# A change to a kernel

A Trainium2 kernel in raw Bass. Each change is traced through the code before it is run; then its result is given, and at the end why.

## The inputs

From the reference program:

~~~python
kernel_name = 'mk_seq_postln_d1_jaxref_r8_d5901f'
_drawn_inputs = setup_inputs
def setup_inputs(seed: int=0):
    np.random.seed(seed)
    _w = jnp.asarray
    def _L0_attn_setup():
        import jax, jax.numpy as jnp
        import numpy as np
        import math
        B, T, C = (2, 256, 256)
        NH, L = (16, 128)
        key = jax.random.key(seed)
        ks = jax.random.split(key, 7)
        s = 0.02
        return {'x': jax.random.normal(ks[0], (B, T, C), dtype=jnp.float32), 'W_lat': jax.random.normal(ks[1], (C, L), dtype=jnp.float32) * s, 'b_lat': jnp.zeros((L,), dtype=jnp.float32), 'W_d': jax.random.normal(ks[2], (C, NH * L), dtype=jnp.float32) * s, 'b_d': jnp.zeros((NH * L,), dtype=jnp.float32), 'W_proj': jax.random.normal(ks[3], (NH * L, C), dtype=jnp.float32) * s, 'b_proj': jnp.zeros((C,), dtype=jnp.float32)}
    _L0_attn_in = _L0_attn_setup()
    def _L0_ffn_setup():
        import jax, jax.numpy as jnp
        import numpy as np
        B, S, D, DFF = (4, 512, 256, 1024)
        CAPACITY_FACTOR = 0.5
        K = int(CAPACITY_FACTOR * S)
        key = jax.random.key(seed)
        ks = jax.random.split(key, 5)
        hidden_states = jax.random.normal(ks[0], (B, S, D), dtype=jnp.float32)
        router_weight = jax.random.normal(ks[1], (D,), dtype=jnp.float32) * 0.02
        router_bias = jnp.zeros((1,), dtype=jnp.float32)
        w1 = jax.random.normal(ks[2], (D, DFF), dtype=jnp.float32) * (1.0 / np.sqrt(D))
        b1 = jnp.zeros((DFF,), dtype=jnp.float32)
        w2 = jax.random.normal(ks[3], (DFF, D), dtype=jnp.float32) * (1.0 / np.sqrt(DFF))
        b2 = jnp.zeros((D,), dtype=jnp.float32)
        return {'hidden_states': hidden_states, 'router_weight': router_weight, 'router_bias': router_bias, 'w1': w1, 'b1': b1, 'w2': w2, 'b2': b2}
    _L0_ffn_in = _L0_ffn_setup()
    _d = {'L0_attn_x': _L0_attn_in['x'], 'L0_attn_W_lat': _L0_attn_in['W_lat'], 'L0_attn_b_lat': _L0_attn_in['b_lat'], 'L0_attn_W_d': _L0_attn_in['W_d'], 'L0_attn_b_d': _L0_attn_in['b_d'], 'L0_attn_W_proj': _L0_attn_in['W_proj'], 'L0_attn_b_proj': _L0_attn_in['b_proj'], 'L0_ffn_router_weight': _L0_ffn_in['router_weight'], 'L0_ffn_router_bias': _L0_ffn_in['router_bias'], 'L0_ffn_w1': _L0_ffn_in['w1'], 'L0_ffn_b1': _L0_ffn_in['b1'], 'L0_ffn_w2': _L0_ffn_in['w2'], 'L0_ffn_b2': _L0_ffn_in['b2']}
    _x0 = _d['L0_attn_x']
    _d['L0_attn_x'] = jax.random.normal(jax.random.fold_in(jax.random.key(seed), 1), (2, 512, 256), dtype=_x0.dtype)
    del _x0
    return _d
def setup_inputs(seed=0):
    import zlib
    import numpy as np
    out = dict(_drawn_inputs(seed))
    spreads = {'L0_attn_b_lat': (0.0, 0.1),
     'L0_attn_b_d': (0.0, 2.0),
     'L0_attn_b_proj': (0.0, 0.1),
     'L0_ffn_b1': (0.0, 0.596),
     'L0_ffn_b2': (0.0, 0.411)}
    factors = {'L0_attn_W_d': 6.639}
    for name, (base, spread) in spreads.items():
        noise = np.random.default_rng([zlib.crc32(name.encode()), seed]).standard_normal(out[name].shape)
        drawn = base * np.exp(spread * noise) if base else spread * noise
        out[name] = jnp.asarray(drawn.astype(out[name].dtype))
    for name, factor in factors.items():
        out[name] = (out[name] * factor).astype(out[name].dtype)
    return out
~~~

## The kernel

This version passes the check below. Parts that the changes do not touch are left out, as marked.

~~~python
import math
from contextlib import ExitStack
import concourse.bass as bass
from concourse import mybir
F32 = mybir.dt.float32
F32R = mybir.dt.float32r
U32 = mybir.dt.uint32
BF16 = mybir.dt.bfloat16
ACT = mybir.ActivationFunctionType
ALU = mybir.AluOpType
P = 128
BATCH, SEQ, DIM = 2, 512, 256
HEADS, LAT = 16, 128
FFN = 1024
KEEP = SEQ // 2
TILES = SEQ // P
CH = DIM // P
FCH = FFN // P
RCH = KEEP // P
UNITS = BATCH * HEADS
# ... lines 21 to 23 left out
P_OFF = [P * (j * (j + 1) // 2) for j in range(TILES)]
# ... lines 25 to 27 left out
def mk_layer_kernel(nc, x, W_lat, b_lat, W_d, b_d, W_proj, b_proj, router_w, router_b,
                    w1, b1, w2, b2, out):
    with ExitStack() as top:
        def sb(name, shape, dt=F32, stack=top):
            return stack.enter_context(nc.sbuf_tensor(name, shape, dt))
        def sem(name):
            return top.enter_context(nc.semaphore(name))
# ... lines 35 to 57 left out
        b2_all = sb("b2_all", [P, DIM])
        rw_all = sb("rw_all", [P, DIM])
        rb_all = sb("rb_all", [P, 1])
        zero = sb("zero", [P, 512])
# ... lines 62 to 79 left out
        rank = sb("rank", [P, TILES])
# ... lines 81 to 85 left out
        bank = [top.enter_context(nc.psum_tensor(f"bank{i}", [P, 512], F32)) for i in range(6)]
        ps_s3, ps_s2, ps_s10, ps_t0, ps_t1, ps_y = bank
        ps_q = ps_s3
        ps_out = top.enter_context(nc.psum_tensor("ps_out", [P, TILES, DIM], F32))
        def sems(name):
            return [sem(f"{name}{b}") for b in range(BATCH)]
# ... lines 92 to 94 left out
        still_filled, filled, ident_done, ident_r_done, consts = (
# ... lines 96 to 109 left out
        scores_ready, negmax_done, exp_done, rinv_done = (
            sem(n) for n in ("scores_ready", "negmax_done", "exp_done", "rinv_done"))
        norm_act, norm_dve = sem("norm_act"), sem("norm_dve")
        pt_ready, pt_last_done, pt_hi_done, pt_lo_done = (
            sem(n) for n in ("pt_ready", "pt_last_done", "pt_hi_done", "pt_lo_done"))
        y_ready, y_hi_done, y_lo_done = sem("y_ready"), sem("y_hi_done"), sem("y_lo_done")
        proj_done, proj_half, out_taken = sem("proj_done"), sem("proj_half"), sem("out_taken")
        stats_done, aggr_done, var_done, rstd_done, ln_done = (
            sems(n) for n in ("stats_done", "aggr_done", "var_done", "rstd_done", "ln_done"))
        dots_done, dots_scaled_done, score_done, score_turned, score_row_done = (
            sems(n) for n in ("dots_done", "dots_scaled_done", "score_done", "score_turned", "score_row_done"))
        lost_done = sems("lost_done")
        compared, rank_ready, rank_done, rank_no_done = (
            sems(n) for n in ("compared", "rank_ready", "rank_done", "rank_no_done"))
# ... lines 124 to 131 stand in the diff
        net_ready = sems("net_ready")
        minus_mean_done, squares_done, last_var_done = (
            sem(n) for n in ("minus_mean_done", "squares_done", "last_var_done"))
        sum_done, stored, routed = sems("sum_done"), sems("stored"), sems("routed")
        def wait(eng, s, value):
            if not isinstance(value, int) or value > 0:
                eng.wait_ge(s, value)
        att = ExitStack()
# ... lines 140 to 150 left out
        wd_raw = [sb(f"wd_raw{s}", [P, CH, LAT], F32, att) for s in range(2)]
        wd_hi = [sb(f"wd_hi{s}", [P, CH, LAT], F32R, att) for s in range(2)]
        wd_lo = [sb(f"wd_lo{s}", [P, CH, LAT], F32R, att) for s in range(2)]
        wp_raw = [sb(f"wp_raw{s}", [P, DIM], F32, att) for s in range(2)]
        wp_hi = [sb(f"wp_hi{s}", [P, DIM], F32R, att) for s in range(2)]
        wp_lo = [sb(f"wp_lo{s}", [P, DIM], F32R, att) for s in range(2)]
        qT_first = [sb(f"qT_first{s}", [P, P], F32, att) for s in range(2)]
# ... lines 158 to 163 stand in the diff
        prob_words = [sb(f"prob_words{s}", [P, P_COLS], F32R, att) for s in range(2)]
        pT_last = sb("pT_last", [P, P], F32, att)
        pT_hi, pT_lo = sb("pT_hi", [P, PT_COLS], F32R, att), sb("pT_lo", [P, PT_COLS], F32R, att)
        att.close()
        xs_hi = sb("xs_hi", [P, BATCH, CH, KEEP], F32R)
        xs_lo = sb("xs_lo", [P, BATCH, CH, KEEP], F32R)
        hid = sb("hid", [P, FCH, KEEP])
        gelu_first = sb("gelu_first", [P, 1])
        hid_hi = sb("hid_hi", [P, BATCH, FCH, KEEP], F32R)
        hid_lo = sb("hid_lo", [P, BATCH, FCH, KEEP], F32R)
        def p_tile(s, j):
            return probs[s][:, P_OFF[j]:P_OFF[j] + (j + 1) * P]
        score_bank = {3: ps_s3[:, :], 2: ps_s2[:, 0:3 * P], 1: ps_s10[:, 2 * P:4 * P], 0: ps_s10[:, 0:P]}
# ... lines 177 to 182 stand in the diff
            def live(self, k):
                return 0 <= self.fixed + k < UNITS
            def batch(self, k):
# ... lines 186 to 202 left out
                            body(Period(i * 2 + q, q, i))
                p = first + 2 * times
        WAKING, AWAKE = 6, 3
# ... lines 206 to 212 stand in the diff
            return x1[:, b * TILES:(b + 1) * TILES, :]
        hidden_banks = [[ps_s10, ps_s2, ps_s3], [ps_s10, ps_s2, ps_s3, ps_y]]
        def hidden_bank(b, f):
            return hidden_banks[b][f % len(hidden_banks[b])][:, 0:KEEP]
        def net_bank(b, r):
            return (ps_t0, ps_t1)[r][:, 0:DIM] if b else ps_out[:, 2 * r, :]
        def chosen_bank(c):
            return (ps_s3, ps_s2)[c][:, 0:KEEP]
        def picked_words(b, r, a, n):
            return picked[:, b, r, a:a + n].bitcast(F32)
        def gate(b, r):
            return picked_words(b, r, GATE, 1)
# ... lines 225 to 282 left out
        def _(pe):
            def product(dst, left, right, first=True, last=True, check=False):
                (lh, ll), (rh, rl) = left, right
                pe.matmul(dst, lh, rh, start=first, stop=False, skip_group_check=check)
                pe.matmul(dst, lh, rl, start=False, stop=False, skip_group_check=check)
                return pe.matmul(dst, ll, rh, start=False, stop=last, skip_group_check=check)
            def turn_x(b):
                for half in range(2):
                    pe.wait_ge(x_in[b][half], 16)
                    for c in range(CH):
# ... lines 293 to 295 left out
                        for j in range(2 * half, 2 * half + 2):
                            last = pe.transpose(dst[:, j * P:(j + 1) * P],
# ... lines 298 to 300 left out
            def project_k(b):
# ... lines 302 to 305 left out
                for c in range(CH):
                    pe.wait_ge(x_split, CH * b + c + 1)
                    last = product(ps_kT, (wlat_hi[:, c, :], wlat_lo[:, c, :]),
                                   (xT_hi[b][:, c, :], xT_lo[b][:, c, :]), c == 0, c == CH - 1)
                last.then_inc(kT_ready, 1)
            def turn_k(b):
# ... lines 312 to 314 left out
                for j in range(TILES):
                    last = pe.transpose(ps_k[:, j * P:(j + 1) * P], kT[b][:, j * P:(j + 1) * P], ident[:, :])
# ... lines 317 to 329 left out
            for c in range(CH):
                last = product(ps_q[:, :], (wd_hi[0][:, c, :], wd_lo[0][:, c, :]),
# ... lines 332 to 336 left out
            def scores(at, js):
# ... lines 338 to 341 left out
                for j in js:
# ... lines 343 to 349 left out
                    if j:
                        last = product(dst, (qT_hi[s][:, t], qT_lo[s][:, t]), (kT_hi[b][:, 0:n], kT_lo[b][:, 0:n]))
                    else:
                        wait(pe, q_first_done, p + 1)
                        last = pe.matmul(dst, qT_first[s][:, :], kT[b][:, 0:P], start=True, stop=True)
                    if j != 1:
                        last.then_inc(scores_ready, 1)
            def turn(at, n):
                p, s = at.p, at.place(-1)
                tiles, dst, _, _ = turns[n]
                if n == 0:
                    wait(pe, norm_act, p)
                    wait(pe, norm_dve, p * 3)
                wait(pe, pt_lo_done, p * 3 - (3, 4, 2)[n])
                if n == 1 and at.fixed - 1 in (AT_TURN, AT_RANK):
                    pe.wait_ge({AT_TURN: score_row_done, AT_RANK: rank_done}[at.fixed - 1][0], 1)
                if at.fixed == 1 and n < CH:
                    pe.wait_ge(x_split, CH + n + 1)
                if at.fixed == 1:
                    pe.wait_ge(ident_r_done, 1)
                a = 0
                for i in tiles:
                    for j in range(i, TILES):
                        last = pe.transpose(dst[:, a:a + P].bitcast(F32R), prob_words[s][:, P_OFF[j] + i * P:P_OFF[j] + (i + 1) * P], ident_r[:, :])
                        a += P
                last.then_inc(pt_ready, 1)
            def queries(at):
                b, s = at.batch(1), at.place(1)
                wait(pe, wd_split, at.p + 2)
                wait(pe, negmax_done, at.p * 4 + 1)
                for c in range(CH):
                    last = product(ps_q[:, :], (wd_hi[s][:, c, :], wd_lo[s][:, c, :]),
                                   (xT_hi[b][:, c, :], xT_lo[b][:, c, :]), c == 0, c == CH - 1)
# ... lines 383 to 388 stand in the diff
                if head == 0:
                    if b:
                        pe.wait_ge(out_taken, 2 * b)
                    else:
                        pe.wait_ge(k_split, BATCH)
                        pe.wait_ge(kT_done, BATCH)
# ... lines 395 to 401 stand in the diff
                last.then_inc(proj_done, 1)
            def values(at):
                p, b = at.p, at.batch(-1)
                if at.fixed - 1 == b * HEADS:
# ... lines 406 to 411 stand in the diff
                    t = slice(PT_OFF[i], PT_OFF[i] + n)
                    product(ps_y[:, SEQ - n:], (k_hi[b][:, i, :], k_lo[b][:, i, :]),
                            (pT_hi[:, t], pT_lo[:, t]), i == 0, False)
                wait(pe, pt_last_done, p)
                pe.matmul(ps_y[:, SEQ - P:], k_last[b][:, :], pT_last[:, :], start=False, stop=True).then_inc(y_ready, 1)
            def turn_scores(b, dst):
                pe.wait_ge(score_done[b], 1)
                for j in range(TILES):
                    last = pe.transpose(dst[:, j * P:(j + 1) * P], score[:, b, j:j + 1].to_broadcast([P, P]), ident[:, :])
                last.then_inc(score_turned[b], 1)
            def rank_cols(b, dst):
                pe.wait_ge(compared[b], TILES)
                for j in range(TILES):
                    for i in range(j + 1):
                        last = pe.matmul(dst[:, j:j + 1], beats[:, i, j * P:(j + 1) * P], ones_bf[:, 0:1],
                                         start=(i == 0), stop=(i == j))
# ... lines 428 to 437 stand in the diff
                pe.wait_ge(gelu_done[0], FCH)
                for j in range(TILES):
                    pe.wait_ge(x1_split[j // 2], 1)
                    pe.wait_ge(sel_done, j + 1)
                    for c in range(CH):
# ... lines 443 to 445 left out
                        last = pe.matmul(chosen_bank(c), x1_lo[:, j, cs], sel[:, j, :], start=False,
                                         stop=(j == TILES - 1), skip_group_check=True)
                        if j == TILES - 1:
                            last.then_inc(gathered[1], 1)
            def hidden(b, fs):
                for f in fs:
                    if f == 0:
                        if b:
                            pe.wait_ge(gelu_done[0], FCH)
                        else:
                            pe.wait_ge(wf_split, len(WF_PERIODS))
                            pe.wait_ge(negmax_done, 4 * UNITS)
                    if f >= len(hidden_banks[b]):
                        pe.wait_ge(gelu_done[b], f - len(hidden_banks[b]) + 1)
                    for c in range(CH):
                        if f == 0:
                            pe.wait_ge(xs_split[b], c + 1)
                        w = slice(c * FFN + f * P, c * FFN + (f + 1) * P)
                        last = product(hidden_bank(b, f), (wf_hi[:, w], wf_lo[:, w]),
                                       (xs_hi[:, b, c, :], xs_lo[:, b, c, :]), c == 0, c == CH - 1)
                    last.then_inc(hid_ready[b], 1)
            def net_out(b, r, fs=range(FCH)):
                for f in fs:
                    if r == 0:
                        if f == 0:
                            if b:
                                pe.wait_ge(rank_done[1], 1)
                            else:
                                pe.wait_ge(out_taken, 2 * BATCH)
                        pe.wait_ge(hid_split[b], f + 1)
                    w = slice(W2_AT + f * DIM, W2_AT + (f + 1) * DIM)
                    t = slice(r * P, (r + 1) * P)
                    last = product(net_bank(b, r), (hid_hi[:, b, f, t], hid_lo[:, b, f, t]),
                                   (wf_hi[:, w], wf_lo[:, w]), f == 0, f == FCH - 1)
                    if f == FCH - 1:
                        last.then_inc(net_ready[b], 1)
            def period(at):
                if at.live(0):
                    scores(at, (3, 2))
# ... lines 485 to 494 stand in the diff
                    queries(at)
                if at.live(1):
                    if at.live(-1):
                        turn(at, 2)
                    if at.fixed == 0:
# ... lines 500 to 518 stand in the diff
                    turn_scores(0, ps_t1)
# ... lines 520 to 532 stand in the diff
        @block.scalar
        def _(act):
            def split_queries(k, place, head):
                wait(act, q_ready, k + 1)
                wait(act, scores_ready, k * 3 - 3)
# ... lines 538 to 560 left out
            def exps(at, js):
                s = at.place(0)
                for j in js:
                    wait(act, negmax_done, at.p * 4 + 4 - j)
                    act.activation(p_tile(s, j), p_tile(s, j), ACT.Exp, bias=negmax[:, s, j:j + 1],
                                   scale=-1.0, accum_out=sums[:, s, j:j + 1]).then_inc(exp_done, 1)
            def turned(at, n):
                wait(act, pt_ready, at.p * 3 - 2 + n)
                if n == 2:
                    act.copy(pT_last[:, :], ps_t0[:, 0:P]).then_inc(pt_last_done, 1)
                act.copy(pT_hi[:, turns[n][3]], turns[n][2]).then_inc(pt_hi_done, 1)
            def period(at):
# ... lines 573 to 580 stand in the diff
                    k_high(1)
                if at.live(-1):
# ... lines 583 to 603 stand in the diff
                    act.mul(p_tile(at.place(0), 3), p_tile(at.place(0), 3),
                            rinv[:, at.place(0), 3:4]).then_inc(norm_act, 1)
                if at.fixed == 0:
                    kT_high(1)
            def x1_high(half):
                act.wait_ge(ln_done[1], 2 * half + 2)
                act.copy(x1_hi[:, 2 * half:2 * half + 2, :],
                         x1[:, TILES + 2 * half:TILES + 2 * half + 2, :]).then_inc(x1_hi_done, 1)
            def row_of_scores(b, src):
                act.wait_ge(score_turned[b], 1)
                if b == 0:
                    act.copy(score_row[:, :], src[:, :]).then_inc(score_row_done[b], 1)
                act.activation(half_tanh[:, b, :], score[:, b, :], ACT.Tanh, bias=0.0, scale=0.5).then_inc(tanh_done[b], 1)
            def gelu(b, f):
                act.wait_ge(hid_ready[b], f + 1)
                if b:
                    act.wait_ge(hid_split[0], f + 1)
                act.activation(hid[:, f, :], hidden_bank(b, f), ACT.Gelu_apprx_tanh,
                               bias=bias_cols[:, B_ONE + f:B_ONE + f + 1], scale=1.0).then_inc(gelu_done[b], 1)
# ... lines 623 to 630 stand in the diff
                hidden_high(b, FCH - 1)
            def chosen():
                for c in range(CH):
# ... lines 634 to 646 stand in the diff
                               scale=-float(DIM), accum_out=squares[:, r:r + 1]).then_inc(squares_done, 1)
        @block.vector
        def _(dve):
            def queries_low(k, place, head):
                wait(dve, q_hi_done, k + 1)
                dve.scalar_tensor_tensor(qT_lo[place][:, P:], ps_q[:, P:], bias_cols[:, bass.ds(head, 1)],
                                         qT_hi[place][:, P:].bitcast(F32), ALU.add, ALU.subtract).then_inc(q_lo_done, 1)
            dve.memset(still[:, :], 0.0).then_inc(still_filled, 1)
            def x_low(b, c):
                dve.wait_ge(x_hi_done, CH * b + c + 1)
                dve.tensor_tensor(xT_lo[b][:, c, :], (ps_t0, ps_t1)[c][:, :],
                                  xT_hi[b][:, c, :].bitcast(F32), ALU.subtract).then_inc(x_split, 1)
# ... lines 659 to 684 left out
            def maxima(at, js):
                s = at.place(0)
                for j in js:
                    dve.tensor_tensor_reduce(p_tile(s, j), score_bank[j], mask_row[:, (TILES - 1 - j) * P:],
                                             -SCALE, -MASKED, ALU.add, ALU.min,
                                             accum_out=negmax[:, s, j:j + 1]).then_inc(negmax_done, 1)
            def turned(at, n):
                wait(dve, pt_hi_done, at.p * 3 - 2 + n)
                _, _, src, dst = turns[n]
                dve.tensor_tensor(pT_lo[:, dst], src, pT_hi[:, dst].bitcast(F32), ALU.subtract).then_inc(pt_lo_done, 1)
            def period(at):
                p = at.p
                if at.fixed - 1 == AT_RANK:
                    ranks(0, ps_t1)
                if at.live(0):
# ... lines 700 to 706 stand in the diff
                if at.fixed == 1:
                    k_low(1)
                if at.fixed == AT_STATS:
                    take_out(0, 1)
                if at.live(0):
                    wait(dve, scores_ready, p * 3 + 2)
                if at.live(-1):
                    turned(at, 0)
                if at.live(0):
                    maxima(at, (2,))
# ... lines 717 to 722 stand in the diff
                    x_low(1, 1)
                    k_low(0)
# ... lines 725 to 735 stand in the diff
                    turned(at, 2)
                s = at.place(0)
                if at.live(0):
                    wait(dve, exp_done, p * 4 + 4)
# ... lines 740 to 742 left out
                if at.live(0):
                    wait(dve, rinv_done, p + 1)
                    for j in (2, 1, 0):
                        dve.tensor_scalar(p_tile(s, j), p_tile(s, j), rinv[:, s, j:j + 1], None,
                                          ALU.mult).then_inc(norm_dve, 1)
                last_piece(at)
            def middle_piece(at):
# ... lines 750 to 765 left out
                if at.fixed == AT_RANK:
                    layernorm_apply(0, 0, (2,))
                if at.fixed == AT_PUSH:
                    layernorm_stats(0, 1, (0,))
                if at.fixed == AT_REST:
                    layernorm_stats(0, 1, (2,))
                if at.fixed == AT_REST_2:
# ... lines 773 to 780 stand in the diff
                if at.fixed == AT_STATS:
                    layernorm_stats(0, 0, (0, 1))
                if at.fixed == AT_STATS_2:
                    layernorm_stats(0, 0, (3,))
                    aggregate(0, 0, (0, 1))
# ... lines 786 to 791 left out
                if at.fixed == AT_COMPARE:
                    compare(0, (1,))
                    gates(0)
# ... lines 795 to 797 left out
                if at.fixed == AT_RANK:
                    layernorm_apply(0, 0, (3,))
                if at.fixed == AT_PUSH:
# ... lines 801 to 810 stand in the diff
                t = slice(b * TILES + 2 * half, b * TILES + 2 * half + 2)
                dve.tensor_tensor(x1[:, t, :], ps_out[:, 2 * half:2 * half + 2, :], x1[:, t, :],
                                  ALU.add).then_inc(out_taken, 1)
            def rows_of(b, which, j):
                return z[:, b, j, :] if which == 2 else x1[:, b * TILES + j, :]
            def layernorm_stats(b, which, tiles):
                for j in tiles:
                    if which == 0:
                        dve.wait_ge(out_taken, 2 * b + j // 2 + 1)
                    elif which == 1:
                        dve.wait_ge(ln_done[b], j + 1)
                    else:
                        dve.wait_ge(sum_done[b], j + 1)
                    dve.bn_stats(st[:, which * BATCH + b, j, :], rows_of(b, which, j)).then_inc(stats_done[b], 1)
            def aggregate(b, which, tiles):
                k = which * BATCH + b
                for j in tiles:
                    dve.wait_ge(stats_done[b], which * TILES + j + 1)
                    dve.bn_aggr(mv[:, k, j, :], st[:, k, j, :]).then_inc(aggr_done[b], 1)
            def variance(b, which, half):
                k = which * BATCH + b
                dve.wait_ge(aggr_done[b], which * TILES + 2 * half + 2)
                t = slice(2 * half, 2 * half + 2)
                if which:
                    dve.tensor_scalar(ve[:, k, t], mv[:, k, t, 1], EPS, None, ALU.add).then_inc(var_done[b], 1)
                else:
                    dve.tensor_scalar(ve[:, k, t], mv[:, k, t, 1], EPS, 0.25, ALU.add, ALU.mult).then_inc(var_done[b], 1)
            def layernorm_apply(b, which, tiles):
                k = which * BATCH + b
                dve.wait_ge(rstd_done[b], 2 * which + tiles[-1] // 2 + 1)
                if which == 0:
                    dve.wait_ge(dots_done[b], tiles[-1] + 1)
                for j in tiles:
                    r = rows_of(b, which, j)
                    dst = z_all[:, b * TILES + j, :] if which == 1 else r
                    dve.tensor_scalar(dst, r, mv[:, k, j, 0:1], rstd[:, k, j:j + 1],
                                      ALU.subtract, ALU.mult).then_inc(ln_done[b], 1)
# ... lines 848 to 874 left out
            def losses(b):
                dve.wait_ge(compared[b], TILES)
                dve.tensor_tensor(lost[:, b, :], behind[:, :], won[:, b, :], ALU.subtract).then_inc(lost_done[b], 1)
            def ranks(b, src):
# ... lines 879 to 881 left out
                dve.tensor_tensor(dst, src[:, 0:TILES], lost[:, b, :], ALU.add).then_inc(rank_done[b], 1)
            def select(tiles):
                dve.wait_ge(rank_done[1], 1)
                for j in tiles:
# ... lines 886 to 891 stand in the diff
                dve.tensor_scalar(x1_row[:, b * TILES:(b + 1) * TILES, GATE], half_tanh[:, b, :], 0.5, 0.5,
                                  ALU.mult, ALU.add).then_inc(gate_done[b], 1)
            def chosen_low():
                for c in range(CH):
                    dve.wait_ge(xs_hi_done[1], c + 1)
                    dve.scalar_tensor_tensor(xs_lo[:, 1, c, :], chosen_bank(c), 0.5, xs_hi[:, 1, c, :].bitcast(F32),
                                             ALU.mult, ALU.subtract).then_inc(xs_split[1], 1)
            def add_up(b, r):
                dve.wait_ge(z_begun[b], r + 1)
                dve.wait_ge(net_ready[b], r + 1)
                dve.scalar_tensor_tensor(z[:, b, r, :], net_bank(b, r), gate(b, r), z[:, b, r, :], ALU.mult, ALU.add,
                                         accum_out=z_sum[:, b, r:r + 1]).then_inc(sum_done[b], 1)
            periods(dve, period)
            for half in range(2):
                take_out(1, half)
                layernorm_stats(1, 0, (2 * half, 2 * half + 1))
                aggregate(1, 0, (2 * half, 2 * half + 1))
                variance(1, 0, half)
            router_dots(1, range(TILES))
            router_scores(1)
# ... lines 912 to 964 stand in the diff
        def _(pool):
            def split(hi, lo, src, hi_done, split_done, number):
                nothing = zero[0:src.shape[0], 0:src.free_size()]
                if len(src.shape) == 3:
                    nothing = nothing.rearrange("p (a c) -> p a c", a=src.shape[1])
                pool.tensor_tensor(hi, src, nothing, ALU.add).then_inc(hi_done, 1)
                wait(pool, hi_done, number + 1)
                pool.tensor_tensor(lo, src, hi.bitcast(F32), ALU.subtract).then_inc(split_done, 1)
            def split_wd(unit, place, use):
                wait(pool, wd_in[place], (use + 1) * 16)
                wait(pool, q_ready, unit - 1)
# ... lines 976 to 987 left out
            last = mask_row[:, SEQ - P:]
# ... lines 989 to 992 left out
            def period(at):
# ... lines 994 to 1004 left out
                if at.fixed == 13:
# ... lines 1006 to 1010 left out
                    pool.iota(behind[:, :], pattern=[[-P, TILES]], base=SEQ - 1, channel_multiplier=-1,
                              allow_small_or_imprecise_dtypes=True).then_inc(consts, 1)
                    pool.memset(minus_half[:, :], -0.5).then_inc(consts, 1)
# ... lines 1014 to 1020 left out
                if at.fixed == AT_VARIANCE:
                    for half in range(2):
# ... lines 1023 to 1033 stand in the diff
                pool.wait_ge(rows_in, 64)
                pool.tensor_tensor(x1_of(b), x_nat[:, b * TILES:(b + 1) * TILES, :],
                                   bproj_all[:, :].unsqueeze(1).broadcast_to([P, TILES, DIM]),
                                   ALU.add).then_inc(x1_started, 1)
            def inverse_deviation(b, which, half):
                k = which * BATCH + b
                t = slice(2 * half, 2 * half + 2)
                pool.wait_ge(consts, CONSTS)
                pool.wait_ge(var_done[b], 2 * which + half + 1)
                pool.tensor_tensor(rstd[:, k, t], ve[:, k, t], minus_half[:, t], ALU.pow).then_inc(rstd_done[b], 1)
            def x1_low(half):
                t = slice(2 * half, 2 * half + 2)
                pool.wait_ge(x1_hi_done, half + 1)
                pool.tensor_tensor(x1_lo[:, t, :], x1[:, TILES + 2 * half:TILES + 2 * half + 2, :],
                                   x1_hi[:, t, :].bitcast(F32), ALU.subtract).then_inc(x1_split[half], 1)
            def push(b):
                pool.wait_ge((rank_no_done if b else rank_done)[b], 1)
                pool.wait_ge(gate_done[b], 1)
                pool.wait_ge(consts, CONSTS)
                for j in range(TILES):
# ... lines 1054 to 1067 stand in the diff
                pool.indirect_dma_start(out.rearrange("b s d -> (b s) d"),
                                        bass.IndirectOffsetOnAxis(ap=picked[:, b, r, ROW_NO:ROW_NO + 1].bitcast(U32), axis=0),
                                        z[:, b, r, :], None).then_inc(routed[b], 16)
            def hidden_low(f):
                pool.wait_ge(hid_hi_done[0], f + 1)
                pool.tensor_tensor(hid_lo[:, 0, f, :], hid[:, f, :], hid_hi[:, 0, f, :].bitcast(F32),
                                   ALU.subtract).then_inc(hid_split[0], 1)
            periods(pool, period)
            for f in range(FCH):
                if f in (6, 7):
                    inverse_deviation(1, 0, f - 6)
                hidden_low(f)
            x1_low(0)
# ... lines 1081 to 1087 stand in the diff
            for r in range(RCH):
                pool.wait_ge(last_var_done, r + 1)
                pool.tensor_tensor(rstd[:, 2 * BATCH + 1, r:r + 1], ve[:, 2 * BATCH + 1, r:r + 1],
# ... lines 1091 to 1110 left out
~~~

## The check

Each version is built for the chip and then run in the instruction-level simulator with its race detector on. The run must end, and the outputs must be finite and agree with the reference within bounds. A version can fail by a data race, a semaphore race, a deadlock, NaN or inf, wrong values, a read of memory that it has not written, or a refusal by the build. The simulator fills memory that was never written with NaN and refuses most reads of bytes that still belong to an earlier tile.

## Change 1, to the kernel above

~~~diff
--- before.py
+++ after.py
@@ -124,8 +124,8 @@
         sel_done = sem("sel_done")
         tanh_done, gate_done = sems("tanh_done"), sems("gate_done")
         x1_hi_done, x1_split = sem("x1_hi_done"), [sem(f"x1_split_{half}") for half in range(2)]
-        pushed, picked_in, b2_gated, z_begun = (
-            sems(n) for n in ("pushed", "picked_in", "b2_gated", "z_begun"))
+        pushed, picked_in, z_begun = (sems(n) for n in ("pushed", "picked_in", "z_begun"))
+        b2_gated = sem("b2_gated")
         gathered, xs_hi_done, xs_split = sems("gathered"), sems("xs_hi_done"), sems("xs_split")
         hid_ready, gelu_done, hid_hi_done, hid_split = (
             sems(n) for n in ("hid_ready", "gelu_done", "hid_hi_done", "hid_split"))
@@ -158,6 +158,7 @@
         qT_hi = [sb(f"qT_hi{s}", [P, SEQ], F32R, att) for s in range(2)]
         qT_lo = [sb(f"qT_lo{s}", [P, SEQ], F32R, att) for s in range(2)]
         yT_hi, yT_lo = sb("yT_hi", [P, SEQ], F32R, att), sb("yT_lo", [P, SEQ], F32R, att)
+        last_yT_hi, last_yT_lo = sb("last_yT_hi", [P, SEQ], F32R, att), sb("last_yT_lo", [P, SEQ], F32R, att)
         words = ExitStack()
         probs = [sb(f"probs{s}", [P, P_COLS], F32, words) for s in range(2)]
         words.close()
@@ -177,6 +178,8 @@
         turns = [([0], ps_t0, ps_t0[:, :], slice(PT_OFF[0], PT_OFF[0] + 4 * P)),
                  ([1], ps_t1, ps_t1[:, 0:3 * P], slice(PT_OFF[1], PT_OFF[1] + 3 * P)),
                  ([3, 2], ps_t0, ps_t0[:, P:3 * P], slice(PT_OFF[2], PT_OFF[2] + 2 * P))]
+        def yT_of(at):
+            return (last_yT_hi, last_yT_lo) if at.fixed == UNITS + 1 else (yT_hi, yT_lo)
         class Period:
             def __init__(self, p, fixed, turn):
                 self.p, self.fixed, self.turn = p, fixed, turn
@@ -206,7 +209,7 @@
         CONSTS = 6
         AT_OUT = HEADS + 1
         (AT_STATS, AT_STATS_2, AT_VARIANCE, AT_DOTS, AT_SCORE, AT_TURN, AT_COMPARE, AT_COMPARE_2, AT_RANK,
-         AT_PUSH, AT_REST, AT_REST_2, AT_REST_3, AT_PICKED) = range(AT_OUT + 1, AT_OUT + 15)
+         AT_PUSH, AT_REST, AT_REST_2, AT_PICKED) = range(AT_OUT + 1, AT_OUT + 14)
         WF_PERIODS = range(13, 29)
         WF_PART = WF_COLS // len(WF_PERIODS)
         def x1_of(b):
@@ -383,6 +386,7 @@
                 last.then_inc(q_ready, 1)
             def project(at):
                 b, s = at.batch(-2), at.place(-2)
+                y_hi, y_lo = yT_of(at)
                 head = at.fixed - 2 - b * HEADS
                 wait(pe, wp_split, at.p - 1)
                 wait(pe, y_lo_done, at.p - 1)
@@ -395,7 +399,7 @@
                         pe.wait_ge(kT_split, BATCH)
                 for j in range(TILES):
                     t = slice(j * P, (j + 1) * P)
-                    last = product(ps_out[:, j, :], (yT_hi[:, t], yT_lo[:, t]), (wp_hi[s][:, :], wp_lo[s][:, :]),
+                    last = product(ps_out[:, j, :], (y_hi[:, t], y_lo[:, t]), (wp_hi[s][:, :], wp_lo[s][:, :]),
                                    head == 0 and j % 2 == 0, head == HEADS - 1, True)
                     if j == 1 and at.fixed == LAST - 1:
                         last.then_inc(proj_half, 1)
@@ -406,6 +410,8 @@
                     pe.wait_ge(k_split, b + 1)
                     pe.wait_ge(k_last_done, b + 1)
                 wait(pe, y_lo_done, p - 1)
+                if at.fixed == AT_PICKED:
+                    pe.wait_ge(xs_split[0], CH)
                 for i in range(TILES - 1):
                     wait(pe, pt_lo_done, p * 3 - 2 + i)
                     n = (TILES - i) * P
@@ -428,10 +434,10 @@
                 last.then_inc(rank_ready[b], 1)
             def turn_picked():
                 pe.wait_ge(picked_in[0], 16)
-                pe.wait_ge(negmax_done, (UNITS - 1) * 4 + 1)
+                pe.wait_ge(y_lo_done, AT_PICKED - 1)
                 for c in range(CH):
                     for r in range(RCH):
-                        last = pe.transpose(ps_s3[:, c * KEEP + r * P:c * KEEP + (r + 1) * P].bitcast(F32R),
+                        last = pe.transpose(ps_y[:, c * KEEP + r * P:c * KEEP + (r + 1) * P].bitcast(F32R),
                                             picked[:, 0, r, c * P:(c + 1) * P], ident_r[:, :])
                 last.then_inc(gathered[0], 1)
             def gather():
@@ -485,10 +491,12 @@
                 if at.fixed == 1:
                     turn_k(1)
                 if at.fixed == UNITS:
-                    hidden(0, range(0, 2))
+                    hidden(0, range(0, 1))
                 if at.live(-1):
                     turn(at, 0)
                     turn(at, 1)
+                if at.fixed == AT_PICKED:
+                    turn_picked()
                 if at.live(0):
                     scores(at, (1, 0))
                 if at.live(1) and at.fixed >= 0:
@@ -500,19 +508,16 @@
                         project_k(1)
                     if at.live(-2):
                         project(at)
-                else:
-                    if at.fixed == AT_PICKED:
-                        turn_picked()
-                    if at.fixed == UNITS:
-                        hidden(0, range(2, 3))
-                    if at.fixed == UNITS + 1:
-                        hidden(0, range(3, 5))
-                    if at.live(-2):
-                        project(at)
-                    if at.live(-1):
-                        turn(at, 2)
+                elif at.live(0):
+                    project(at)
+                    turn(at, 2)
+                elif at.live(-1):
+                    hidden(0, range(1, 3))
+                    turn(at, 2)
                 if at.live(-1):
                     values(at)
+                if at.fixed in (UNITS, UNITS + 1):
+                    project(at)
                 if at.fixed in (AT_TURN, AT_RANK):
                     pe.wait_ge(pt_lo_done, at.p * 3 - 1)
                 if at.fixed == AT_TURN:
@@ -520,13 +525,14 @@
                 if at.fixed == AT_RANK:
                     rank_cols(0, ps_t1)
             periods(pe, period)
-            hidden(0, range(5, FCH))
+            hidden(0, range(3, FCH))
             net_out(0, 0)
             turn_scores(1, ps_t0)
             net_out(0, 1, range(0, 6))
             rank_cols(1, ps_t1)
-            net_out(0, 1, range(6, FCH))
+            net_out(0, 1, range(6, 7))
             gather()
+            net_out(0, 1, range(7, FCH))
             hidden(1, range(FCH))
             for r in range(RCH):
                 net_out(1, r)
@@ -573,8 +579,9 @@
                 p = at.p
                 if at.live(-2):
                     wait(act, y_ready, p - 1)
-                    wait(act, proj_done, p - 2)
-                    act.copy(yT_hi[:, :], ps_y[:, :]).then_inc(y_hi_done, 1)
+                    if at.fixed != UNITS + 1:
+                        wait(act, proj_done, p - 2)
+                    act.copy(yT_of(at)[0][:, :], ps_y[:, :]).then_inc(y_hi_done, 1)
                 if at.fixed - 1 == AT_TURN:
                     row_of_scores(0, ps_t1)
                 if at.fixed == 1:
@@ -583,21 +590,18 @@
                     wait(act, y_ready, p - 1)
                     turned(at, 0)
                     turned(at, 1)
-                if at.fixed == UNITS:
-                    act.wait_ge(consts, CONSTS)
-                    act.activation(gelu_first[:, :], zero[:, 0:1], ACT.Gelu_apprx_tanh)
+                if at.fixed == AT_PICKED:
+                    act.wait_ge(gathered[0], 1)
+                    act.mul(xs_hi[:, 0, :, :].rearrange("p c k -> p (c k)"), ps_y[:, :], 0.5).then_inc(xs_hi_done[0], 1)
                 if at.live(0):
                     exps(at, (3, 2))
                 if at.live(1) and at.fixed >= 0:
                     split_queries(p + 1, at.place(1), at.head(1))
-                if at.fixed == AT_PICKED:
-                    act.wait_ge(gathered[0], 1)
-                    act.mul(xs_hi[:, 0, :, :].rearrange("p c k -> p (c k)"), ps_s3[:, :], 0.5).then_inc(xs_hi_done[0], 1)
                 if at.live(-1):
                     turned(at, 2)
                 if at.fixed == UNITS:
-                    gelu(0, 0)
-                    gelu(0, 1)
+                    act.wait_ge(consts, CONSTS)
+                    act.activation(gelu_first[:, :], zero[:, 0:1], ACT.Gelu_apprx_tanh)
                 if at.live(0):
                     exps(at, (1, 0))
                     wait(act, rinv_done, p + 1)
@@ -623,8 +627,8 @@
             def hidden_high(b, f):
                 act.wait_ge(gelu_done[b], f + 1)
                 act.copy(hid_hi[:, b, f, :], hid[:, f, :]).then_inc(hid_hi_done[b], 1)
-            def hidden_layer(b, begun):
-                for f in range(begun, FCH):
+            def hidden_layer(b):
+                for f in range(FCH):
                     gelu(b, f)
                     if f:
                         hidden_high(b, f - 1)
@@ -634,13 +638,12 @@
                     act.wait_ge(gathered[1], c + 1)
                     act.mul(xs_hi[:, 1, c, :], chosen_bank(c), 0.5).then_inc(xs_hi_done[1], 1)
             periods(act, period)
-            hidden_high(0, 0)
-            hidden_layer(0, 2)
+            hidden_layer(0)
             row_of_scores(1, ps_t0)
             for half in range(2):
                 x1_high(half)
             chosen()
-            hidden_layer(1, 0)
+            hidden_layer(1)
             for r in range(RCH):
                 act.wait_ge(sum_done[1], r + 1)
                 act.activation(squared[:, r, :], z[:, 1, r, :], ACT.Square, bias=z_sum[:, 1, r:r + 1],
@@ -700,7 +703,8 @@
                     wait(dve, scores_ready, p * 3 + 1)
                 if at.live(-2):
                     wait(dve, y_hi_done, p - 1)
-                    dve.tensor_tensor(yT_lo[:, :], ps_y[:, :], yT_hi[:, :].bitcast(F32),
+                    y_hi, y_lo = yT_of(at)
+                    dve.tensor_tensor(y_lo[:, :], ps_y[:, :], y_hi[:, :].bitcast(F32),
                                       ALU.subtract).then_inc(y_lo_done, 1)
                 if at.live(0):
                     maxima(at, (3,))
@@ -717,6 +721,11 @@
                     wait(dve, scores_ready, p * 3 + 3)
                 if at.live(-1):
                     turned(at, 1)
+                if at.fixed == AT_PICKED:
+                    dve.wait_ge(xs_hi_done[0], 1)
+                    dve.scalar_tensor_tensor(xs_lo[:, 0, :, :].rearrange("p c k -> p (c k)"), ps_y[:, :], 0.5,
+                                             xs_hi[:, 0, :, :].rearrange("p c k -> p (c k)").bitcast(F32),
+                                             ALU.mult, ALU.subtract).then_inc(xs_split[0], CH)
                 if at.live(0):
                     maxima(at, (1, 0))
                 if at.fixed == 0:
@@ -725,11 +734,6 @@
                 middle_piece(at)
                 if at.live(1) and at.fixed >= 0:
                     queries_low(p + 1, at.place(1), at.head(1))
-                if at.fixed == AT_PICKED:
-                    dve.wait_ge(xs_hi_done[0], 1)
-                    dve.scalar_tensor_tensor(xs_lo[:, 0, :, :].rearrange("p c k -> p (c k)"), ps_s3[:, :], 0.5,
-                                             xs_hi[:, 0, :, :].rearrange("p c k -> p (c k)").bitcast(F32),
-                                             ALU.mult, ALU.subtract).then_inc(xs_split[0], CH)
                 if at.fixed == 0:
                     kT_bias(1)
                 if at.live(-1):
@@ -773,8 +777,6 @@
                     aggregate(0, 1, range(TILES))
                     variance(0, 1, 0)
                     variance(0, 1, 1)
-                if at.fixed == AT_REST_3:
-                    layernorm_apply(0, 1, (0,))
             def last_piece(at):
                 if at.fixed == AT_OUT:
                     take_out(0, 0)
@@ -801,10 +803,8 @@
                     layernorm_stats(0, 1, (1,))
                 if at.fixed == AT_REST:
                     layernorm_stats(0, 1, (3,))
-                if at.fixed == AT_REST_3:
-                    layernorm_apply(0, 1, (1,))
-                if at.fixed == AT_PICKED:
-                    layernorm_apply(0, 1, (2, 3))
+                if at.fixed == UNITS:
+                    layernorm_apply(0, 1, range(TILES))
             def take_out(b, half):
                 dve.wait_ge(*((proj_half, 1) if b and half == 0 else (proj_done, (b + 1) * HEADS)))
                 dve.wait_ge(x1_started, b + 1)
@@ -886,6 +886,7 @@
                     dve.tensor_scalar(sel[:, j, :], iota_row[:, :], rank[:, j:j + 1], None,
                                       ALU.is_equal).then_inc(sel_done, 1)
             def rank_numbers():
+                dve.wait_ge(rank_done[1], 1)
                 dve.tensor_copy(rank_no[:, 1, :], rank[:, :]).then_inc(rank_no_done[1], 1)
             def gates(b):
                 dve.wait_ge(tanh_done[b], 1)
@@ -912,53 +913,61 @@
             layernorm_apply(1, 0, (0, 1))
             compare(1, range(TILES))
             losses(1)
+            gates(1)
             layernorm_apply(1, 0, (2, 3))
             ranks(1, ps_t1)
+            rank_numbers()
             select((0, 1))
             dve.wait_ge(x1_hi_done, 2)
             dve.tensor_tensor(x1_lo[:, 2:TILES, :], x1[:, TILES + 2:2 * TILES, :], x1_hi[:, 2:TILES, :].bitcast(F32),
                               ALU.subtract).then_inc(x1_split[1], 1)
             select((2, 3))
-            rank_numbers()
-            gates(1)
+            layernorm_stats(1, 1, range(TILES))
             chosen_low()
+            aggregate(1, 1, range(TILES))
+            variance(1, 1, 0)
+            variance(1, 1, 1)
+            for r in range(RCH):
+                add_up(0, r)
             def hidden_low(f):
                 dve.wait_ge(hid_hi_done[1], f + 1)
                 dve.tensor_tensor(hid_lo[:, 1, f, :], hid[:, f, :], hid_hi[:, 1, f, :].bitcast(F32),
                                   ALU.subtract).then_inc(hid_split[1], 1)
             for f in range(FCH):
                 hidden_low(f)
-                if f < TILES:
-                    layernorm_stats(1, 1, (f,))
-                    aggregate(1, 1, (f,))
-                elif f == TILES:
-                    variance(1, 1, 0)
-                    variance(1, 1, 1)
-                else:
-                    layernorm_apply(1, 1, (f - TILES - 1,))
-            layernorm_apply(1, 1, (3,))
+                if f in (0, 1):
+                    layernorm_stats(0, 2, (f,))
+                if f == 2:
+                    aggregate(0, 2, range(RCH))
+                    variance(0, 2, 0)
+                if f in (4, 5):
+                    layernorm_apply(0, 2, (f - 4,))
+                if f in (6, 7):
+                    layernorm_apply(1, 1, (f - 6,))
+            layernorm_apply(1, 1, (2, 3))
+            dve.wait_ge(picked_in[1], 16)
             for r in range(RCH):
-                add_up(0, r)
-            layernorm_stats(0, 2, range(RCH))
-            aggregate(0, 2, range(RCH))
-            variance(0, 2, 0)
+                dve.scalar_tensor_tensor(z[:, 1, r, :], b2_all[:, :], gate(1, r), picked_words(1, r, 0, DIM),
+                                         ALU.mult, ALU.add).then_inc(z_begun[1], 1)
             add_up(1, 0)
-            layernorm_apply(0, 2, range(RCH))
             def last_variance(r):
                 dve.wait_ge(squares_done, r + 1)
                 dve.tensor_scalar(ve[:, 2 * BATCH + 1, r:r + 1], squares[:, r:r + 1], 1.0 / DIM ** 3, EPS,
                                   ALU.mult, ALU.add).then_inc(last_var_done, 1)
-            def last_apply(r):
+            def last_mean(r):
                 dve.wait_ge(sum_done[1], r + 1)
                 dve.tensor_scalar(minus_mean[:, r:r + 1], z_sum[:, 1, r:r + 1], -1.0 / DIM, None,
                                   ALU.mult).then_inc(minus_mean_done, 1)
+            def last_apply(r):
                 dve.wait_ge(rstd_done[1], 4 + r + 1)
                 dve.wait_ge(minus_mean_done, r + 1)
                 dve.tensor_scalar(z[:, 1, r, :], z[:, 1, r, :], minus_mean[:, r:r + 1], rstd[:, 2 * BATCH + 1, r:r + 1],
                                   ALU.add, ALU.mult).then_inc(ln_done[1], 1)
             last_variance(0)
+            last_mean(0)
             last_apply(0)
             add_up(1, 1)
+            last_mean(1)
             last_variance(1)
             last_apply(1)
         @block.gpsimd
@@ -1023,11 +1032,10 @@
                         inverse_deviation(0, 0, half)
                 if at.fixed == AT_PUSH:
                     push(0)
-                if at.fixed == AT_REST_3:
+                if at.fixed == AT_PICKED:
                     for half in range(2):
                         inverse_deviation(0, 1, half)
-                if at.fixed == AT_PICKED:
-                    begin_z(0)
+                    begin_z()
             def start_x1(b):
                 for half in range(2):
                     pool.wait_ge(x_in[b][half], 16)
@@ -1054,14 +1062,14 @@
                     pool.wait_ge(ln_done[b], j + 1)
                     pool.indirect_dma_start(ranked[b], bass.IndirectOffsetOnAxis(ap=rank_no[:, b, j:j + 1], axis=0),
                                             x1_row[:, b * TILES + j, :], None).then_inc(pushed[b], 16)
-            def begin_z(b):
-                pool.wait_ge(picked_in[b], 16)
+            def begin_z():
+                pool.wait_ge(picked_in[0], 16)
                 pool.wait_ge(rows_in, 64)
                 for r in range(RCH):
-                    pool.tensor_scalar(z[:, b, r, :], b2_all[:, :], gate(b, r), None, ALU.mult).then_inc(b2_gated[b], 1)
-                    pool.wait_ge(b2_gated[b], r + 1)
-                    pool.tensor_tensor(z[:, b, r, :], z[:, b, r, :], picked_words(b, r, 0, DIM),
-                                       ALU.add).then_inc(z_begun[b], 1)
+                    pool.tensor_scalar(z[:, 0, r, :], b2_all[:, :], gate(0, r), None, ALU.mult).then_inc(b2_gated, 1)
+                    pool.wait_ge(b2_gated, r + 1)
+                    pool.tensor_tensor(z[:, 0, r, :], z[:, 0, r, :], picked_words(0, r, 0, DIM),
+                                       ALU.add).then_inc(z_begun[0], 1)
             def put_back(b, r):
                 pool.wait_ge(stored[b], 32)
                 pool.wait_ge(ln_done[b], 2 * TILES + r + 1)
@@ -1081,7 +1089,6 @@
             push(1)
             for half in range(2):
                 inverse_deviation(1, 1, half)
-            begin_z(1)
             inverse_deviation(0, 2, 0)
             for r in range(RCH):
                 put_back(0, r)
~~~

### Trace

1. Hunks in order.
- Semaphores: `b2_gated` becomes one semaphore.
- Buffers: `last_yT_hi/lo`, 2 KiB per partition each, join the `att` stack. `yT_of` picks them at fixed 33.
- `AT_REST_3` goes, so `AT_PICKED` becomes 30.
- `project` reads `yT_of`. `values` gains an `xs_split[0]` wait at 30.
- `turn_picked` moves from `ps_s3` to `ps_y`, before `scores(1,0)`.
- PE periods 31 to 33 and the tail: `hidden(0)` is re-split and `project` moves after `values`.
- ACT: the yT copy, the xs_hi multiply and the gelus move.
- DVE: xs_lo moves, `layernorm_apply(0,1)` goes to period 32, and the tail is reordered. `z_begun[1]` becomes a DVE operation.
- Pool: `begin_z` serves batch 0 only.

2. Constants. `range(18, 31)` has 13 values for 13 names, from AT_STATS=18 to AT_REST_2=29 and AT_PICKED=30. No printed line still names `AT_REST_3`. `inverse_deviation(0,1,half)` stays in period 30, after `variance(0,1,…)` in 29.

3. Is `ps_y` free for the transposes at period 30? It holds the y of unit 28, with y_ready 29. ACT copies it to `yT_hi` and DVE subtracts after `wait(dve, y_hi_done, p - 1)`, raising y_lo_done to 29. `pe.wait_ge(y_lo_done, AT_PICKED - 1)` waits for 29, so both readers are finished. The four transposes fill columns 0 to 511, one bank exactly. ACT waits for `gathered[0]` and DVE for `xs_hi_done[0]`, so the two never share the bank at once. `values(30)` rewrites it only after `pe.wait_ge(xs_split[0], CH)`; DVE adds CH=2 in one increment.

4. Can period 30 form a cycle?
- PE runs scores(3,2), turns 0 and 1, `turn_picked`, scores(1,0), queries, project, turn 2, values.
- DVE reaches y_lo after scores_ready 91, which precedes `turn_picked`. Its wait for scores_ready 93 needs scores(1,0), whose predecessor needs only y_lo 29 and `picked_in[0]`.
- ACT does turned 0 and 1, then waits `gathered[0]`, then exps(3,2). DVE xs_lo needs only ACT's multiply. Then maxima(1,0) proceeds, and PE queries needs negmax 121, produced by the earlier maxima(3).
- No cycle shows. `picked_in[0]` comes from a queue whose lines are left out; its indirect source, `push(0)`, is at 27.

5. xs is now written one period earlier, and xs is allocated after `att.close()`, so it can share bytes with attention buffers. Could queries for unit 31, reading `xT_hi[1]` in period 30, meet the xs_lo write? The xs pair takes the first 8 KiB after the close. What lies there is declared in lines 140 to 150, which are left out. This stays open and cannot be counted as a fault.

6. Periods 31 to 33.
- 31: `elif at.live(0)` gives project of unit 29, then turn 2, then values.
- 32: `hidden(0, f=0)` waits negmax 128, which releases the score banks; f=1 and f=2 use ps_s2 and ps_s3 and need no gelu wait. Then turn 2, values of unit 31 behind y_lo_done 31, and project of unit 30 from the ordinary yT.
- 33: only project of unit 31.

Each unit is projected once, so proj_done still reaches 32 in order.

7. ACT at 33 drops the proj_done wait. Would it overwrite yT of unit 30 while project(32) reads it? The target there is `last_yT_hi`, and DVE uses the same `yT_of`. project(33) reads that pair after y_lo_done 32. That closes the WAR. `at.fixed == 33` is the same test on all three engines.

8. Does a tail write reach `last_yT` before project(33) ends? PE has issued hidden f=0..2 by then, so ACT may do gelu 0..2 and hid_hi 0..1, and Pool hid_lo 0..1. hid_lo begins 32 KiB and 4 bytes (plus padding) after the reuse point. last_yT begins 25 KiB after the end of the left-out buffers: weights 12, queries 9, yT 4. They meet only for a left-out size near 3 to 13 KiB. That size cannot be read. The previous version permitted even more gelu and hid_hi writes before project(33), so the exposure of `wp_hi` shrinks. Later f lie behind project on PE, whose matmuls complete in program order, as the Trainium skill's TensorE page states.

9. Hidden layer 0. `hidden_layer(0)` now runs f=0..7, with hidden_high of f-1 each time and 7 last: eight gelus and eight splits. PE's f=3 waits gelu_done 1. `net_out(0,1)` is split at 6 and 7 with gather between. Gather uses ps_s3 and ps_s2 while the open sum lies in `ps_out[:,2,:]`, a different bank, so its start flags do not clear the other's bits.

10. DVE tail. `gates(1)` waits tanh_done, raised by ACT after score_turned[1]; nothing in that chain waits on gates. `rank_numbers` moved before select, and its new wait `rank_done[1], 1` orders the rank read. Batch-1 stats raise stats_done to 8 before `aggregate(1,1)`, and var_done to 4; Pool answers after push(1) with rstd_done 3 and 4.

11. `add_up(0,r)` now precedes hidden_low of batch 1. It needs net_ready[0]=2, and PE finishes f=7 before hidden(1), right after gather. Gather needs sel_done 4 and x1_split, both issued earlier on DVE. No cycle. Then sum_done feeds stats at f=0 and 1, aggr_done[0] reaches 10, variance at f=2 gives var_done[0]=5, and Pool's `inverse_deviation(0,2,0)` gives rstd_done[0]=5 for f=4. ln_done[0] goes 9, 10, after period 32 gave 5 to 8.

12. New DVE z start: in0 `b2_all`, scalar `gate(1,r)`, in1 the picked words, all SBUF at partition 0. Who orders the `b2_all` load before DVE? Pool's `rows_in, 64` precedes z_begun[0], for which add_up(0,0) waited, so the order is transitive. picked_in[1] is waited for directly. `add_up(1,0)` waits z_begun[1], covering the same-engine RAW. All layernorm_apply(1,1) pieces are issued before the picked_in wait, so ln_done[1]=8 does not hang on it.

13. End. last_mean(0) comes before last_apply(0), and last_mean(1) follows add_up(1,1) with its sum_done wait. z is overwritten only after squares_done and rstd_done. Pool's final rstd needs put_back(0), whose ln_done[0] 9 and 10 are already issued.

14. Weighing. No fault follows from printed lines. The riskiest new access is the transpose into `ps_y` at period 30, closed by `pe.wait_ge(y_lo_done, AT_PICKED - 1)` before it and the xs_split wait after. What remains is the left-out aliasing (first a race on xs against xT) and 4 KiB of SBUF whose total cannot be formed. A pass is the expectation.

Verdict before the run: it passes the check (chance of passing: 76 in 100).

### Result

The version passed the check. It also gave the right result on a Trainium2 chip.

## Why change 1 passed

A near version failed with a data race:

~~~text
RaceCondition: Single-core race (core 0)
READ(rank) without proper synchronization with prior op WRITE(rank) which is DVE instruction #631, but this READ is only synchronized with DVE instructions through #627.
Prior Instruction I-3820 : DVE TensorTensor wait:S[lost_done1]>=1 out=[dt.float32@rank_set:[[4, 128], [1, 4]]] in=[dt.float32@bank4_set:[[512, 128], [1, 4]], dt.float32@lost_set+4:[[8, 128], [1, 4]]] op=AluOpType.add  update:S[rank_done1]++1
Current Instruction I-3821 : DVE TensorCopy out=[dt.uint32@rank_no_set+4:[[8, 128], [1, 4]]] in=[dt.float32@rank_set:[[4, 128], [1, 4]]]  update:S[rank_no_done1]++1
  F
~~~

From that version to this one:

~~~diff
--- before.py
+++ after.py
@@ -887,4 +887,5 @@
                                       ALU.is_equal).then_inc(sel_done, 1)
             def rank_numbers():
+                dve.wait_ge(rank_done[1], 1)
                 dve.tensor_copy(rank_no[:, 1, :], rank[:, :]).then_inc(rank_no_done[1], 1)
             def gates(b):
~~~

The riskiest place is the move of `rank_numbers()` on the DVE queue. `ranks(1, ps_t1)` writes `rank` with a TensorTensor that raises `rank_done[1]`, and the new order issues `rank_numbers()` directly behind it. In the passing kernel the copy stood after `select((0, 1))` and `select((2, 3))`, whose first line is `dve.wait_ge(rank_done[1], 1)`. That wait had already ordered the copy behind the write.

After the move the copy comes before any `select`, so it needs a wait of its own: the added `dve.wait_ge(rank_done[1], 1)`.

The near version lacks only that line. Its message names the pair: I-3820, the add into `rank`, and I-3821, the TensorCopy of `rank` into `rank_no`, which carries no wait. The read was synchronized with DVE instructions only through #627, while the write is #631.

The deciding rule is that queue order on the Vector engine does not make a read after write safe. It comes from the message and from the VectorE page of the Trainium skill, where consecutive Vector operations without a semaphore can read stale values on trn2. The near version on a chip: not run.

Another move, the transposes into `ps_y`, is kept by `pe.wait_ge(y_lo_done, AT_PICKED - 1)` before and `pe.wait_ge(xs_split[0], CH)` after.

The trace in hindsight. The forecast was right. Step 10 met the place that the near version breaks: "its new wait `rank_done[1], 1` orders the rank read". It did not add that `select` had supplied this wait before; step 14 ranked the `ps_y` transpose as riskiest instead.

Step 8 is false in one number: "3 to 13 KiB". `hid_lo` of f=0 and 1 covers 32 to 34 KiB after the reuse point, and `last_yT` covers 25 to 29 KiB plus the left-out size, so they meet for about 3 to 9 KiB.

Step 4 gives a wrong order: in period 30 `at.live(1)` holds, so PE runs `turn(at, 2)` before `project(at)`. Step 11 is wrong that both `x1_split` semaphores are raised on DVE: `x1_split[0]` comes from Pool's `x1_low(0)`, and only `x1_split[1]` from DVE. Neither changes the verdict.

Steps 5 and 8 rested on the left-out lines 140 to 150. The passing run settles their races, and the space total, for the simulator; on the chip the right result was seen, but that run proves no ordering.

To carry over. When a Vector instruction is moved ahead of another one whose semaphore wait it relied on, check that a wait or an explicit drain before the moved read still covers the write, because same-queue order does not cover a read after write.
